# A change to a kernel

A Trainium2 kernel in Tile. Each change is traced through the code before it is run; then its result is given, and at the end why.

## The inputs

From the reference program:

~~~python
kernel_name = 'mk_seq_postln_d1_jaxref_r4_0c7530'
_drawn_inputs = setup_inputs
def setup_inputs(seed: int=0):
    np.random.seed(seed)
    _w = jnp.asarray
    def _L0_attn_setup():
        import jax, jax.numpy as jnp
        import numpy as np
        B, T, D = (1, 1024, 256)
        H, KD, VD = (16, 64, 64)
        MIN_THETA, MAX_THETA = (1.0, 10000.0)
        def _sin_cos(t, d, dtype):
            half = d // 2
            p = jnp.arange(half, dtype=dtype) / (half - 1)
            thetas = MIN_THETA * (MAX_THETA / MIN_THETA) ** p
            pos = jnp.arange(t, dtype=dtype)[:, None] / thetas[None, :]
            return (jnp.sin(pos), jnp.cos(pos))
        def _rope(x, sin, cos):
            d = x.shape[-1] // 2
            x_hi, x_lo = (x[..., :d], x[..., d:])
            y_lo = x_lo * cos + x_hi * sin
            y_hi = x_hi * cos - x_lo * sin
            return jnp.concatenate([y_lo, y_hi], axis=-1)
        key = jax.random.key(seed)
        k0, k1, k2 = jax.random.split(key, 3)
        x = jax.random.normal(k0, (B, T, D), dtype=jnp.float32)
        W_in = jax.random.normal(k1, ((2 * KD + VD) * H, D), dtype=jnp.float32) * 0.02
        b_in = jnp.zeros(((2 * KD + VD) * H,), dtype=jnp.float32)
        W_out = jax.random.normal(k2, (D, H * VD), dtype=jnp.float32) * 0.02
        b_out = jnp.zeros((D,), dtype=jnp.float32)
        return {'x': x, 'W_in': W_in, 'b_in': b_in, 'W_out': W_out, 'b_out': b_out}
    _L0_attn_in = _L0_attn_setup()
    def _L0_ffn_setup():
        import jax, jax.numpy as jnp
        import numpy as np
        N_EXPERTS = 16
        TOP_K = int(N_EXPERTS * 0.2)
        EPS = 1e-12
        key = jax.random.key(seed)
        ks = jax.random.split(key, 6)
        B, T, D, H, E = (4, 256, 256, 512, N_EXPERTS)
        x = jax.random.normal(ks[0], (B, T, D), dtype=jnp.float32)
        gate = jax.random.normal(ks[1], (D, E), dtype=jnp.float32)
        W1 = jax.random.normal(ks[2], (E, D, H), dtype=jnp.float32) * (1.0 / np.sqrt(D))
        b1 = jax.random.normal(ks[3], (E, H), dtype=jnp.float32) * 0.02
        W2 = jax.random.normal(ks[4], (E, H, D), dtype=jnp.float32) * (1.0 / np.sqrt(H))
        b2 = jax.random.normal(ks[5], (E, D), dtype=jnp.float32) * 0.02
        return {'x': x, 'gate': gate, 'W1': W1, 'b1': b1, 'W2': W2, 'b2': b2}
    _L0_ffn_in = _L0_ffn_setup()
    _d = {'L0_attn_x': _L0_attn_in['x'], 'L0_attn_W_in': _L0_attn_in['W_in'], 'L0_attn_b_in': _L0_attn_in['b_in'], 'L0_attn_W_out': _L0_attn_in['W_out'], 'L0_attn_b_out': _L0_attn_in['b_out'], 'L0_ffn_gate': _L0_ffn_in['gate'], 'L0_ffn_W1': _L0_ffn_in['W1'], 'L0_ffn_b1': _L0_ffn_in['b1'], 'L0_ffn_W2': _L0_ffn_in['W2'], 'L0_ffn_b2': _L0_ffn_in['b2']}
    _x0 = _d['L0_attn_x']
    _d['L0_attn_x'] = jax.random.normal(jax.random.fold_in(jax.random.key(seed), 1), (4, 1024, 256), dtype=_x0.dtype)
    del _x0
    return _d
def setup_inputs(seed=0):
    import zlib
    import numpy as np
    out = dict(_drawn_inputs(seed))
    spreads = {'L0_attn_b_in': (0.0, 0.1), 'L0_attn_b_out': (0.0, 0.1)}
    factors = {'L0_ffn_b1': 5.124, 'L0_ffn_b2': 3.541}
    for name, (base, spread) in spreads.items():
        noise = np.random.default_rng([zlib.crc32(name.encode()), seed]).standard_normal(out[name].shape)
        drawn = base * np.exp(spread * noise) if base else spread * noise
        out[name] = jnp.asarray(drawn.astype(out[name].dtype))
    for name, factor in factors.items():
        out[name] = (out[name] * factor).astype(out[name].dtype)
    return out
~~~

## The kernel

This version passes the check below. Parts that the changes do not touch are left out, as marked.

~~~python
from contextlib import ExitStack, nullcontext
import numpy as np
import concourse.bass as bass
import concourse.tile as tile
from concourse import mybir
from concourse._compat import with_exitstack
from concourse.bass import ds, ts
from concourse.masks import make_causal_mask, make_identity
FP = mybir.dt.float32
I32 = mybir.dt.int32
AF = mybir.ActivationFunctionType
ALU = mybir.AluOpType
AX = mybir.AxisListType
PSUM = bass.MemoryType.PSUM
SYNC = mybir.DependencyInfo(mybir.DependencyClass.Sync, mybir.DependencyReason.DATA)
NO_SYNC = mybir.DependencyInfo(mybir.DependencyClass.NoSync, mybir.DependencyReason.DATA)
P = 128
B, T, D = 4, 1024, 256
H, KD = 16, 64
NP = H // 2
HF = H * KD
DC = D // P
TC = T // P
NG = T // 512
NT = B * T
E, TOPK, FF = 16, 3, 512
FC = FF // P
NTC = NT // P
NTB = NT // 512
LN_EPS = 1e-5
GATE_EPS = 1e-12
BIG = 1e30
S_BITS = 8
S = 1 << S_BITS
SH = S // P
REG = NT // S
NBLK = E * (REG + 1) + 1
DX = D + 8
ID, GT, RK = D, D + 2, D + 5
# ... lines 40 to 42 left out
NHALF = (TOPK * NT + E * (P - 1)) // P - TOPK * NT // P
NHUSUAL = E // 2
NUSUAL = NL1 + NL2 + NHUSUAL
# ... lines 46 to 48 left out
WROW = B2_AT + D
SCALE = -0.125
DVE, ACT, PE = "dve", "act", "pe"
ALONE = ("bn_stats", "bn_aggr", "tensor_reduce", "reciprocal")
class Later:
    def __init__(self, engine, kind, todo, keep=lambda i: i):
        self.engine, self.kind, self.todo, self.keep = engine, kind, todo, keep
    def __getattr__(self, name):
        op = getattr(self.engine, name)
        def later(*args, **kw):
            n = max(int(np.prod(a.shape[1:])) for a in args if hasattr(a, "shape"))
            if self.kind == ACT:
                us = 0.15 + n / 1200
            elif name.startswith("bn"):
                us = 0.07 + n / 960
            else:
                us = 0.18 + n / (360 if name == "tensor_tensor_scan" else 960)
            self.todo.append(
                (self.kind, us, name in ALONE, lambda: self.keep(op(*args, **kw)))
            )
        return later
def layernorm(dve, act, pool, acc, n, eps_t):
    stats = pool.tile([P, n, 6], FP, tag="ln_stats", name="ln_stats", bufs=1)
    mv = pool.tile([P, n, 2], FP, tag="ln_mv", name="ln_mv", bufs=1)
    rstd = pool.tile([P, n], FP, tag="ln_rstd", name="ln_rstd", bufs=1)
    off = pool.tile([P, n], FP, tag="ln_off", name="ln_off", bufs=1)
# ... lines 75 to 86 left out
def attention(
    tc, ap_, ident, eps_t, zero, router, sums, v_d,
    x, xT, w_qk, w_v, b_qk, b_v, w_outT, b_out, cos_t, sin_t,
):
    nc = tc.nc
    with ExitStack() as ctx:
        def pool(name, bufs, **kw):
            return ctx.enter_context(tc.tile_pool(name=name, bufs=bufs, **kw))
# ... lines 95 to 112 left out
        def load_x(b, g):
            xts[b, g] = xp.tile([P, DC, 512], FP, tag="xT", name="xT")
            return nc.sync.dma_start(out=xts[b, g], in_=xT_v[b, :, :, ts(g, 512)])
        def load_acc(b):
            accs[b] = ap_.tile([P, TC, DX], FP, tag="acc", name="acc")
            late(nc.sync.dma_start(out=accs[b][:, :, :D], in_=x_v[b]))
        wqk, wv, wo = {}, {}, {}
        def load_qk(n):
            wqk[n] = wp.tile([P, DC, 2, P], FP, tag="wqk", name="wqk")
            return nc.sync.dma_start(out=wqk[n], in_=w_qk[n % NP])
        def load_v(n):
            wv[n] = wp.tile([P, DC, 2 * P], FP, tag="wv", name="wv")
            return nc.sync.dma_start(out=wv[n], in_=w_v[n % NP // 2])
        def load_o(n):
            wo[n] = wop.tile([P, D], FP, tag="wo", name="wo")
            return nc.sync.dma_start(out=wo[n], in_=w_outT[ts(n % NP, P)])
# ... lines 129 to 131 left out
        bqk = cp.tile([P, 2, NP], FP, tag="bqk")
        bv = cp.tile([P, NP], FP, tag="bv")
        cos = rp.tile([P, T], FP, tag="cos")
        sin = rp.tile([P, T], FP, tag="sin")
# ... lines 136 to 140 left out
        mask = cp.tile([P, 512], FP, tag="mask")
        nc.gpsimd.memset(mask[:, : 512 - P], 0.0)
        make_causal_mask(nc, mask[:, 512 - P :], BIG / SCALE)
        bo = cp.tile([P, D], FP, tag="bo")
        def load_rest():
            late(nc.sync.dma_start(out=bv, in_=b_v))
            late(nc.sync.dma_start(out=bo, in_=b_out.partition_broadcast(P)))
            load_acc(0)
        def load_router(dve):
            router.start(late, dve)
            for d in sums:
                late(nc.sync.dma_start(
                    out=d[NT:].rearrange("(p h) d -> p (h d)", p=P), in_=zero
                ))
        def residual(b, h):
            a = accs[b][:, ts(h, TC // 2), :D]
            after(nc.gpsimd.tensor_tensor(
                a, a, bo.unsqueeze(1).to_broadcast([P, TC // 2, D]), ALU.add,
            ), "divide")
        def store_x(b):
            nc.sync.dma_start(
                out=sums[0][ds(b * T, T)].rearrange("(c p) d -> p c d", p=P),
                in_=accs[b][:, :, :D],
            )
            late(nc.sync.dma_start(
                out=sums[1][ds(b * T, T)].rearrange("(p c) d -> p (c d)", p=P)
                .rearrange("p (k n) -> p k n", n=512),
                in_=zero.unsqueeze(1).to_broadcast([P, T * D // (P * 512), 512]),
            ))
        def normalise(b, small):
            layernorm(nc.vector, nc.scalar, small, accs[b], TC, eps_t)
            store_x(b)
        todo, spare, first, scatters = [], [], [], []
        def fill(kind, us, alone=False, port=0.0):
            t = 0.0
            while True:
                q = todo if todo and todo[0][0] == kind else spare if kind == DVE else []
                if not q:
                    break
                _, cost, single, go = q[0]
                start = t if single else max(t, port)
                if start + cost / 2 >= us or (alone and not single):
                    break
                t = start + cost
                q.pop(0)
                go()
        def behind_exp(i):
            return after(i, "exp")
        def scatter(k):
            for _ in range(min(k, len(scatters))):
                scatters.pop(0)()
        def batch_done(b):
            dve = Later(nc.vector, DVE, todo)
            layernorm(dve, Later(nc.scalar, ACT, todo, behind_exp), sp, accs[b], TC, eps_t)
            todo.append((ACT, 0.0, False, lambda: store_x(b)))
            rows = router.batch(b, accs[b], ps_s, "s", ps_s, "s", todo, behind_exp)
            todo.append((DVE, 0.0, True, lambda: scatters.extend(rows)))
            if b == B - 3:
                todo.append((DVE, 0.0, True, lambda: first.extend(
                    router.sure_list(Later(nc.vector, DVE, spare), 0, NL0)
                )))
        rot = {}
        raws, swps = {}, {}
        def project(n, i, g, kind=None):
            b, p = divmod(n, NP)
            if i == 0:
                half = rot[n, 0, g] = qkp.tile([P, 512], FP, tag=f"rotq{g}", name="rotq")
                part = raw = qkp.tile([P, 512], FP, tag="rawq", name="rawq")
                whole = True
            else:
                whole = (n, 1) in rot
                if not whole:
                    rot[n, 1] = qkp.tile([P, T], FP, tag="rotk", name="rotk")
                    raws[n] = qkp.tile([P, T], FP, tag="rawk", name="rawk", bufs=1)
                half, raw = rot[n, 1][:, ts(g, 512)], raws[n]
                part = raw[:, ts(g, 512)]
            ps = ps_s.tile([P, 512], FP, tag="s", name="pp")
# ... lines 218 to 230 left out
            if whole:
                if i == 0:
                    swp = swps[n, 0, g] = qkp.tile([P, 512], FP, tag="swq", name="swq")
                else:
                    swp = swps[n, 1] = qkp.tile([P, T], FP, tag="swk", name="swk", bufs=1)
                for r in range(4):
                    nc.sync.dma_start(out=swp[ts(r, 32), :], in_=raw[ts(r ^ 1, 32), :])
        def rotate(n, i, g=None):
            key = (n, i) if i else (n, i, g)
            swp, res = swps.pop(key), rot[key]
            eng = nc.vector if n == 0 and i else nc.gpsimd
            first = eng.tensor_tensor(
                swp, swp, cos if i else cos[:, ts(g, 512)], ALU.mult
            )
            if "divide" in order:
                after(first, "divide")
            eng.tensor_tensor(res, res, swp, ALU.add)
        def values(n, cc):
            b = n // NP
            v = vp.tile([P, 2, 2, P], FP, tag="v", name="v")
            ps = ps_s.tile([P, 2, 2 * P], FP, tag="s", name="vv")
# ... lines 252 to 259 left out
            if n // 2 not in vds:
                vds[n // 2] = v_d.tile([NG, 2, 32, 2, 4, 2 * P], FP, tag="v_d", name="v_d")
# ... lines 262 to 267 left out
        def spread(n, g, c=None):
            vr = vrp.tile([P, 16 if c is None else 8, P], FP, tag=f"v{g}{c}", name="vr")
            vrs[n, g, c] = vr
            v = vds[n // 2][g, n % 2]
            if c is not None:
                v = v[:, c : c + 1]
            for a in range(4):
                late(nc.sync.dma_start(out=vr[ts(a, 32)], in_=v.rearrange("q c k d -> q (c k d)")))
        probs = {}
        def scores(n, qcs, kind=None):
            k = rot[n, 1]
            parts = []
            for hh in range(2):
                pr = pp.tile([P, T], FP, tag="p", name="p")
# ... lines 282 to 285 left out
            for qc in qcs:
                w = (qc + 1) * P
                for k0 in range(0, w, 512):
                    n_k = min(512, w - k0)
                    for hh in range(2):
                        if qcs == (1, 0) and qc == 0:
                            s = parts[hh][4][:, 2 * P :]
                        else:
                            s = ps_s.tile([P, 512], FP, tag="s", name="s")
                        parts.append((qc, hh, k0, n_k, s))
                        nc.tensor.matmul(
                            s[:, :n_k], lhsT=rot[n, 0, qc // 4][ts(hh, KD), ts(qc % 4, P)],
# ... lines 298 to 300 left out
            for qc, hh, k0, n_k, s in parts:
                last = k0 + n_k == (qc + 1) * P
                m = sp.tile([P, 1], FP, tag=f"nmax{hh}", name="nmax")
# ... lines 304 to 313 left out
                if last:
                    pr = probs[n, qc, hh]
                    if hh == 0:
                        rsum = sp.tile([P, 2], FP, tag="rsum", name="rsum")
                        ends.append((qc, rsum))
                    order["exp"] = nc.scalar.activation(
                        pr, pr, AF.Exp, bias=m, scale=-1.0, accum_out=rsum[:, hh : hh + 1]
                    )
            return ends
        order = {}
        def after(i, kind):
            tc.add_manual_dep(i.ins, order[kind].ins.name, NO_SYNC, reason="issue order")
            return i
        def divide(n, ends, kind):
            for qc, rsum in ends:
                rinv = sp.tile([P, 2], FP, tag="rinv", name="rinv")
                order["inverse"] = after(nc.vector.reciprocal(rinv, rsum), kind)
                for hh in range(2):
                    pr = probs[n, qc, hh]
                    order["divide"] = router.behind = nc.gpsimd.tensor_scalar(
                        pr, pr, rinv[:, hh : hh + 1], 1.0, ALU.mult, ALU.mult
                    )
        turned = {}
        def turn(n, i, hh, h, kind):
            if n not in turned:
                turned[n] = (
                    tp.tile([P, 2, 4, 29, 32], FP, tag="first", name="t_first"),
                    tp.tile([P, 2, 4, 13, 32], FP, tag="last", name="t_last"),
                )
            n_j = min(4, i + 1 - 4 * h)
            order["turn"] = router.on_dve = after(nc.vector.transpose(
                turned[n][h][:, hh, :, ds(i - 4 * h, n_j, step=7 - 4 * h), :],
                probs[n, i, hh][:, ds(512 * h, n_j * P)].rearrange("p (j u q) -> p u j q", u=4, q=32),
            ), kind)
        st = {}
        def product(n, j):
            if j == TC - 1:
                st[n] = [ps_y.tile([P, 512], FP, tag="y", name="y_ps") for _ in range(4)]
# ... lines 352 to 355 left out
            for u in range(4):
                for hh in range(2):
                    for a in range(4):
                        if j == TC - 1 and a < u:
                            continue
                        nc.tensor.matmul(
                            st[n][a][ts(hh, KD), ds(32 * j, 32 * (TC - j))],
                            lhsT=v[ts(a, 32), c * 8 + 2 * u + jh % 2, ts(hh, KD)],
                            rhs=t[ts(a, 32), hh, u, ds(at, TC - j), :],
                            start=(j == TC - 1 and u == 0), stop=(j == 0 and u == 3),
                            skip_group_check=True,
                        )
        def close(n):
            p = n % NP
            yT = yp.tile([P, TC, 4, 32], FP, tag="yT")
            for a, y in enumerate(st.pop(n)):
                nc.scalar.activation(
                    yT[:, :, a, :], y[:, : 2 * P].rearrange("p (i q) -> p i q", q=32),
                    AF.Identity, bias=bv[:, p : p + 1],
                )
            st[n] = yT.rearrange("p i a q -> p (i a q)")
        def out(n, h):
            ps = ps_s.tile([P, 2, D], FP, tag="s", name="oo")
            for v in range(2):
                nc.tensor.matmul(
                    ps[:, v, :], lhsT=st[n][:, ts(2 * h + v, P)], rhs=wo[n],
                    start=True, stop=True,
                )
            return accs[n // NP][:, ds(2 * h, 2), :D], ps
        chunks = [(7,), (6,), (5,), (4,), (3, 2), (1, 0)]
        n_slots = len(chunks)
        n_pairs = B * NP
        for i, g in ((1, 0), (1, 1), (0, 1), (0, 0)):
            project(0, i, g)
# ... lines 390 to 394 left out
        def one_of(n):
            return 0 <= n < n_pairs
        with tc.manual_schedule(engines={mybir.EngineType.PE, mybir.EngineType.DVE}):
            for n in range(n_pairs + 2):
# ... lines 399 to 401 left out
                for k in range(n_slots):
                    here, before, ahead = (one_of(n + i) for i in (0, -1, 1))
                    part, ends, last = None, [], "scores"
                    if before:
                        scatter(1 if k == 0 else 2 if k == 2 and here else 0)
                        if k == 0:
                            fill(ACT, 4.0)
                    if k == 2:
                        fill(DVE, 2.2, port=0.9)
                        fill(ACT, 4.0)
                    if k == 1:
                        fill(DVE, 0.7, True)
                    if here:
                        ends = scores(n, chunks[k])
                    m, kk = divmod(n * n_slots + k - 2, n_slots)
                    rows = [(qc, h) for h in (1, 0) for qc in chunks[kk] if qc >= 4 * h]
                    def turns(last):
                        qc, h = rows.pop(0)
                        for hh in range(2 if one_of(m) else 0):
                            turn(m, qc, hh, h, last)
                            last = "turn"
                        return last
                    if k == 2:
                        last = turns(last)
                    if k == 5:
                        fill(DVE, 0.6, True)
                    if k in (2, 5) and ahead:
                        project(n + 1, 0, int(k == 2), last)
                        last = "part"
                    if k == 2 and before:
                        product(n - 1, 0)
                        close(n - 1)
                    if k in (3, 4) and here:
                        product(n, 10 - k)
                    if k in (0, 3, 4, 5) and one_of(n - 1 - (k == 0)):
                        part = out(n - 1 - (k == 0), (k - 3) % 4 if k else 3)
                    if k in (3, 5):
                        fill(PE, 0.5 if k == 3 else 2.7)
                    if k == 5 and here:
                        product(n, 5)
                    if k != 2:
                        last = turns(last)
                    if k == 0 and ahead:
                        project(n + 1, 1, 0, last)
                        last = "part"
                    if part:
                        a, ps = part
                        order["sum"] = after(nc.vector.tensor_tensor(a, ps, a, ALU.add), last)
                        last = "sum"
                    if k == 2:
                        fill(DVE, 0.8)
                    while rows:
                        last = turns(last)
                    if k == 1 and ahead:
                        project(n + 1, 1, 1, last)
                        fill(PE, 1.0)
                        last = "part"
                    if k == 5 and here:
                        scatter(1)
                    if n == n_pairs and k > 3:
                        fill(DVE, 9.0)
                    divide(n, ends, last)
                    if k in (3, 4) and n == n_pairs - 1:
                        scatter(2)
                    if k == 0 and one_of(n + 2) and n % 2 == 0:
                        late(load_v(n + 2))
                    if k == 0 and one_of(n):
                        spread(n, 1, 1)
                    if k == 1 and one_of(n):
                        late(load_o(n))
                        spread(n, 1, 0)
                        if one_of(n + 2):
                            late(load_qk(n + 2))
                    if k == 4 and one_of(n):
                        spread(n, 0)
                    if ahead:
                        if k == 2:
                            rotate(n + 1, 1)
                        elif k == 3:
                            rotate(n + 1, 0, 1)
                    if k == 0 and one_of(n):
                        rotate(n, 0, 0)
                    if k < 2 and before:
                        product(n - 1, 4 - 2 * k)
                        product(n - 1, 3 - 2 * k)
                    m = n + 2 - n % 2
                    if k in (3, 4) and one_of(m):
                        values(m, 2 * (n % 2) + k - 3)
                    if k in (1, 2) and n == 0:
                        values(0, k - 1)
                    if k in (0, 4):
                        if n < 2 and k == 4 * (1 - n):
                            residual(0, n)
                    if p == 0 and 0 < b < B and k in (0, 2):
                        residual(b, k // 2)
                    if k == 0 and p == 1 and 0 < b < B:
                        batch_done(b - 1)
                if b + 1 < B:
                    if p == NP - 1:
                        load_acc(b + 1)
                    if p == 4:
                        late(load_x(b + 1, 0))
                    if p == 6:
                        late(load_x(b + 1, 1))
            while todo:
                fill(todo[0][0], BIG)
            assert not spare
        return first, accs[B - 1], scatters, lambda small: normalise(B - 1, small)
class Router:
    def __init__(self, tc, ctx, ident, given, xs):
        self.tc, self.nc = tc, tc.nc
        self.ident, self.given, self.xs = ident, given, xs
        self.done = None
        self.kp = ctx.enter_context(tc.tile_pool(name="r_keep", bufs=1))
        self.rp = ctx.enter_context(tc.tile_pool(name="r_tmp", bufs=1))
    def start(self, late, dve):
        nc = self.nc
        def const(name, shape, pool=self.kp):
            a = self.given[name]
            t = pool.tile(shape, FP, tag=name, name=name)
            late(nc.sync.dma_start(out=t, in_=a.partition_broadcast(P) if len(a.shape) == 1 else a))
            return t
        c = self.consts = {
            "rank": const("rank", [P, E]),
            "base": const("base", [P, E]),
            "tile": const("tile", [P, NL2]),
            "tok": const("tok", [P, NTC]),
            "tri": const("tri", [P, P]),
        }
        self.gate_sb = self.kp.tile([P, DC, E], FP, tag="gate", name="gate_sb")
        late(nc.sync.dma_start(
            out=self.gate_sb, in_=self.given["gate"].rearrange("(c p) e -> p c e", p=P)
        ))
        c["ones"] = self.kp.tile([P, P], FP, tag="ones", name="ones")
        dve.memset(c["ones"], 1.0)
        c["base_blk"] = self.kp.tile([P, E], FP, tag="base_blk", name="base_blk")
        dve.tensor_scalar_mul(c["base_blk"], c["base"], 1.0 / S)
        self.at = self.kp.tile([P, E], FP, tag="at", name="at")
        dve.tensor_copy(self.at, c["base"])
        self.zeros = self.kp.tile([P, E * TC], FP, tag="zeros", name="zeros")
        dve.memset(self.zeros, 0.0)
        late(nc.sync.dma_start(out=self.xs[(NBLK - 1) * S :], in_=self.given["pad"]))
    def batch(self, b, acc, ps_t, t_tag, ps_p, p_tag, todo, keep=lambda i: i):
        nc, rp, kp, tc = self.nc, self.rp, self.kp, self.tc
        full = [P, TC, E]
        lg = rp.tile(full, FP, tag="lg", name="lg")
        st = {}
        def last(i):
            st["last"] = i
            return i
        dve, act = Later(nc.vector, DVE, todo, last), Later(nc.scalar, ACT, todo, keep)
        def bc(t):
            return t.unsqueeze(2).to_broadcast(full)
        def turn(tb):
            t = rp.tile([P, DC, 512], FP, tag="x2T", name="x2T")
            for c in range(DC):
                ps = ps_t.tile([P, 512], FP, tag=t_tag, name="x2_ps")
                for u in range(4):
                    nc.tensor.transpose(ps[:, ts(u, P)], acc[:, tb * 4 + u, ts(c, P)], self.ident)
                keep(nc.scalar.copy(t[:, c, :], ps))
            st["x2T"] = t
        def logits(tb):
            ps = ps_p.tile([P, 4, E], FP, tag=p_tag, name="lg_ps")
            for u in range(4):
                for c in range(DC):
                    nc.tensor.matmul(
                        ps[:, u, :], lhsT=st["x2T"][:, c, ts(u, P)], rhs=self.gate_sb[:, c, :],
                        start=(c == 0), stop=(c == DC - 1),
                    )
            keep(nc.scalar.copy(lg[:, ts(tb, 4), :], ps))
        tot = rp.tile([P, E, TC], FP, tag="tot", name="tot")
        slot = rp.tile(full, FP, tag="slot", name="slot")
        picks = rp.tile(full, FP, tag="picks", name="picks")
        def count():
            ps = ps_p.tile([P, 2, TC, E], FP, tag=p_tag, name="cnt_ps")
            for i, k in enumerate(("tri", "ones")):
                nc.tensor.matmul(
                    ps[:, i, :, :], lhsT=self.consts[k], rhs=picks, start=True, stop=True
                )
            keep(nc.scalar.copy(tot, ps[:, 1, :, :].rearrange("p c e -> p e c")))
            keep(nc.scalar.copy(slot, ps[:, 0, :, :]))
        def pe(us, go):
            todo.append((PE, us, False, go))
        pe(0.9, lambda: turn(0))
        pe(1.8, lambda: logits(0))
        pe(0.9, lambda: turn(1))
        pe(1.8, lambda: logits(1))
        top = rp.tile([P, TOPK, TC], FP, tag="top", name="top")
        dve.tensor_reduce(top[:, 0, :], lg, AX.X, ALU.max)
        dve.tensor_tensor(lg, lg, bc(top[:, 0, :]), ALU.subtract)
        pr = rp.tile(full, FP, tag="pr", name="pr")
        act.activation(pr, lg, AF.Exp)
        gr = rp.tile([P, TOPK, TC], FP, tag="gr", name="gr")
        s = rp.tile([P, TC], FP, tag="s", name="s")
        hots = rp.tile([P, TOPK, TC, E], FP, tag="hots", name="hots")
# ... lines 597 to 602 left out
                dve.tensor_reduce(top[:, r, :], lg, AX.X, ALU.max)
                dve.tensor_tensor(hot, lg, bc(top[:, r, :]), ALU.is_equal)
                dve.tensor_tensor(hot, hot, rank_b, ALU.mult)
            dve.tensor_reduce(best, hot, AX.X, ALU.max)
            dve.tensor_tensor(hot, rank_b, bc(best), ALU.is_equal)
            if r < TOPK - 1:
                dve.scalar_tensor_tensor(lg, hot, -3e38, lg, ALU.mult, ALU.add)
            if r == 0:
                dve.memset(gr[:, 0, :], 1.0)
                dve.tensor_reduce(s, pr, AX.X, ALU.add)
                dve.reciprocal(s, s)
            else:
                dve.tensor_tensor(picks, hots[:, 0] if r == 1 else picks, hot, ALU.add)
        act.activation(gr[:, 1:, :], top[:, 1:, :], AF.Exp)
        pe(0.5, count)
        by = s.unsqueeze(1).to_broadcast([P, TOPK, TC])
        dve.tensor_tensor(gr, gr, by, ALU.mult)
        dve.tensor_tensor(s, gr[:, 0, :], gr[:, 1, :], ALU.add)
        dve.tensor_tensor(s, s, gr[:, 2, :], ALU.add)
        dve.tensor_scalar_max(s, s, GATE_EPS)
        dve.reciprocal(s, s)
        dve.tensor_tensor(
            acc[:, :, GT : GT + TOPK].rearrange("p c r -> p r c"), gr, by, ALU.mult
        )
        def number():
            before = st["last"]
            last(nc.vector.tensor_copy(
                acc[:, :, ID:GT],
                self.consts["tok"][:, ts(b, TC)].unsqueeze(2).to_broadcast([P, TC, GT - ID]),
            ))
            tc.add_manual_dep(st["last"].ins, before.ins.name, NO_SYNC, reason="issue order")
        todo.append((DVE, 0.2, True, number))
        flat = pr.rearrange("p c e -> p (c e)")
        upto = flat.rearrange("p (e c) -> p e c", e=E)
        dve.tensor_tensor_scan(
            flat, tot.rearrange("p e c -> p (e c)"), self.zeros,
            0.0, ALU.add, ALU.add,
        )
        dve.tensor_tensor(tot, upto, tot, ALU.subtract)
        shift = rp.tile([P, E], FP, tag="shift", name="shift")
        dve.tensor_tensor(shift, self.at, tot[:, :, 0], ALU.subtract)
        dve.tensor_tensor(tot, tot, shift.unsqueeze(2).to_broadcast([P, E, TC]), ALU.add)
        dve.tensor_tensor(self.at, upto[:, :, TC - 1], shift, ALU.add)
        dve.tensor_tensor(slot, slot, tot.rearrange("p e c -> p c e"), ALU.add)
        slots = rp.tile([P, TOPK, TC], I32, tag="slots", name="slots")
        mine = rp.tile([P, TOPK, TC, E], FP, tag="mine", name="mine")
        dve.tensor_tensor(
            mine, hots, slot.unsqueeze(1).to_broadcast([P, TOPK, TC, E]), ALU.mult
        )
        dve.tensor_reduce(top, mine, AX.X, ALU.add)
        dve.tensor_copy(slots, top)
        st["slots"] = slots
        def scatter(c, r):
            i = nc.gpsimd.indirect_dma_start(
                out=self.xs,
                out_offset=bass.IndirectOffsetOnAxis(ap=st["slots"][:, r, c : c + 1], axis=0),
                in_=acc[:, c, :], in_offset=None,
            )
            self.apart(i, f"scatter{b}", "two tokens of an expert have two rows")
            tc.add_manual_dep(
                i.ins, self.behind.ins.name, NO_SYNC, reason="issue order"
            )
            return i
        return [lambda c=c, r=r: scatter(c, r) for c in range(TC) for r in range(TOPK)]
    def apart(self, i, group, reason):
        self.tc.declare_no_dep(i.ins, group=group, reason=reason)
        self.tc.add_to_no_dep_group(group, i.ins)
    def count(self, dve):
        cnt = self.rp.tile([P, E], FP, tag="cnt", name="cnt")
        dve.tensor_tensor(cnt, self.at, self.consts["base"], ALU.subtract)
        return cnt
    def blocks(self, dve, cnt, tag, bits=S_BITS):
        i = self.rp.tile([P, E], I32, tag="int", name="int")
        dve.tensor_copy(i, cnt)
        dve.tensor_scalar(
            i, i, bits, bits, ALU.logical_shift_right, ALU.logical_shift_left
        )
        out = self.kp.tile([P, E], FP, tag=tag, name=tag)
        dve.tensor_copy(out, i)
        dve.tensor_scalar_mul(out, out, 1.0 / (1 << bits))
        return out
    def upto(self, dve, n, tag):
        g = n.shape[1]
        incl = self.kp.tile([P, g], FP, tag=tag + "i", name=tag + "i")
        dve.tensor_tensor_scan(incl, n, self.zeros[:, :g], 0.0, ALU.add, ALU.add)
        excl = self.kp.tile([P, g], FP, tag=tag + "e", name=tag + "e")
        dve.tensor_tensor(excl, incl, n, ALU.subtract)
        return incl, excl
    def tiles(self, dve, k, n_tiles, start, incl, excl, q):
        rp, kp = self.rp, self.kp
        g, n_blk = start.shape[1], NBLK * S // q
        full = [P, n_tiles, g]
        step = rp.tile([P, 2 * E], FP, tag="step", name="step")[:, :g]
        dve.tensor_tensor(step, start, excl, ALU.subtract)
        rise = rp.tile([P, 2 * E], FP, tag="rise", name="rise")[:, :g]
        dve.tensor_tensor(rise[:, : g - 1], step[:, 1:], step[:, : g - 1], ALU.subtract)
        dve.tensor_scalar(
            rise[:, g - 1 :], step[:, g - 1 :], -1.0, 4.0 * n_blk, ALU.mult, ALU.add
        )
        tile_n = self.consts["tile"][:, :n_tiles]
        le = rp.tile([P, NL2, 2 * E], FP, tag="le", name="le")[:, :n_tiles, :g]
        dve.tensor_tensor(
            le, incl.unsqueeze(1).to_broadcast(full), tile_n.unsqueeze(2).to_broadcast(full),
            ALU.is_le,
        )
        et = rp.tile([P, NL2], FP, tag="et", name="et")[:, :n_tiles]
        dve.tensor_reduce(et, le, AX.X, ALU.add)
        dve.tensor_scalar_min(et, et, float(g - 1))
        if g > E:
            over = rp.tile([P, NL2], FP, tag="over", name="over")[:, :n_tiles]
            dve.tensor_scalar(over, et, float(E), -float(E), ALU.is_ge, ALU.mult)
            dve.tensor_tensor(et, et, over, ALU.add)
        expert = kp.tile([P, n_tiles], I32, tag=f"expert{k}", name=f"expert{k}")
        dve.tensor_copy(expert, et)
        rank = kp.tile([P, n_tiles], FP, tag=f"rank{k}", name=f"rank{k}")
        dve.tensor_scalar(rank, et, -1.0, float(E), ALU.mult, ALU.add)
        dve.tensor_tensor(le, le, rise.unsqueeze(1).to_broadcast(full), ALU.mult)
        blk = rp.tile([P, NL2], FP, tag="blk", name="blk")[:, :n_tiles]
        dve.tensor_reduce(blk, le, AX.X, ALU.add)
        dve.scalar_tensor_tensor(blk, blk, step[:, 0:1], tile_n, ALU.add, ALU.add)
        dve.tensor_scalar_min(blk, blk, float(n_blk - 1))
        block = kp.tile([P, n_tiles], I32, tag=f"block{k}", name=f"block{k}")
        dve.tensor_copy(block, blk)
        return expert, block, rank
    def ends(self, dve):
        i = self.kp.tile([P, E], I32, tag="ends", name="ends")
        dve.tensor_copy(i, self.at)
        def pad(e):
            v = self.nc.sync.value_load(i[0:1, e : e + 1], min_val=0, max_val=(NBLK - 2) * S)
            d = self.nc.sync.dma_start(out=self.xs[ds(v, S)], in_=self.given["pad"])
            self.apart(d, f"scatter{B - 1}", "the rows behind an expert's last")
        return [lambda e=e: pad(e) for e in range(E)]
    def taken(self, dve, excl, n, limit, tag):
        out = self.kp.tile([P, n.shape[1]], FP, tag=tag, name=tag)
        dve.tensor_scalar(out, excl, -1.0, float(limit), ALU.mult, ALU.add)
        dve.tensor_scalar_max(out, out, 0.0)
        dve.tensor_tensor(out, out, n, ALU.min)
        return out
    def sure_list(self, dve, k, limit):
        n = self.blocks(dve, self.count(dve), f"full{k}")
        start = self.consts["base_blk"]
        if self.done is not None:
            dve.tensor_tensor(n, n, self.done, ALU.subtract)
            start = self.kp.tile([P, E], FP, tag="from", name="from")
# ... lines 747 to 754 left out
    def second_lists(self, dve):
# ... lines 756 to 758 left out
        n = kp.tile([P, 2 * E], FP, tag="items", name="items")
        start = kp.tile([P, 2 * E], FP, tag="start", name="start")
        whole, odd = n[:, :E], n[:, E:]
# ... lines 762 to 773 left out
        dve.tensor_scalar_mul(whole, whole, float(SH))
        incl, excl = self.upto(dve, n, "s")
        self.used = kp.tile([P, 1], I32, tag="used", name="used")
        dve.tensor_copy(self.used, incl[:, 2 * E - 1 :])
        return wide, self.tiles(dve, 3, NHALF, start, incl, excl, P)
def moe(tc, router, first, late_rows, last_norm, acc, ident, eps_t, wall, xs, sums, out):
    nc = tc.nc
    with ExitStack() as ctx:
        def pool(name, bufs, **kw):
            return ctx.enter_context(
                tc.tile_pool(name=name, bufs=bufs, reuse_waits="tile", **kw)
            )
        xp = pool("m_x", 7)
        gp = pool("m_g", 8)
        wp = pool("m_w", 5)
        xgp = pool("m_xg", 2)
        hp = pool("m_h", 2)
        yp = pool("m_y", 8)
        op = pool("m_out", NTC // 4)
        sp = pool("m_small", 3)
        ps_t = pool("ps_t", 2, space=PSUM)
        ps_h = pool("ps_h", 3, space=PSUM)
        ps_o = pool("ps_o", 2, space=PSUM)
        ps_r = pool("ps_r", 1, space=PSUM)
        wall_v = wall.rearrange("(e p) r -> e p r", p=P)
        st = {}
        lists = [first, None, None, None]
        order = [(0, i) for i in range(NL0)] + [(1, i) for i in range(NL1 - NL0)]
        n_first = NL2 - 3 * NHUSUAL
        order += [(2, i) for i in range(n_first)]
        for i in range(NHUSUAL):
            order += [(2, n_first + 3 * i + u) for u in range(3)] + [(3, i)]
        order += [(3, i) for i in range(NHUSUAL, NHALF)]
        def of(t):
            k, i = order[t]
            return lists[k], i
        def halves(t):
            return 1 if order[t][0] == 3 else SH
        def sums_of(t):
            return sums[1 if NUSUAL - 6 <= t < NUSUAL else t % 2]
        def behind(i):
            tc.add_manual_dep(i.ins, router.behind.ins.name, NO_SYNC, reason="issue order")
            router.behind = i
            return i
        rows_v = {
            1: xs.rearrange("(k p) d -> k p d", p=P),
            SH: xs.rearrange("(k p h) d -> k p (h d)", p=P, h=SH),
        }
        def load(t):
            (expert, block, _), i = of(t)
            nh = halves(t)
            x = xp.tile([P, SH, DX], FP, tag="x", name="x")
            k = nc.sync.value_load(
                block[0:1, i : i + 1], min_val=0, max_val=NBLK * SH // nh - 1
            )
            d = nc.sync.dma_start(
                out=x[:, :nh].rearrange("p h d -> p (h d)"),
                in_=rows_v[nh][ds(k, 1)].rearrange("o p r -> (o p) r"),
            )
            if t < NL0:
                router.apart(d, f"scatter{B - 2}", "whole blocks of the earlier batches")
            if t < NL1:
                router.apart(d, f"scatter{B - 1}", "whole blocks of the earlier batches")
            w = wp.tile([P, WROW], FP, tag="w", name="w")
            e = nc.sync.value_load(expert[0:1, i : i + 1], min_val=0, max_val=E - 1)
            nc.sync.dma_start(out=w, in_=wall_v[ds(e, 1)].rearrange("o p r -> (o p) r"))
            st[t] = [x, w]
        def turn(t):
            (_, _, rank), i = of(t)
            x, nh = st[t][0], halves(t)
            ps = ps_t.tile([P, DC, S], FP, tag="t")
            for c in range(DC):
                for h in range(nh):
                    nc.tensor.transpose(ps[:, c, ts(h, P)], x[:, h, ts(c, P)], ident)
            xg = xgp.tile([P, DC, S], FP, tag="xg")
            with in_turn(t < NUSUAL):
                small(t, xg, ps)
        def in_turn(usual=True):
            return tc.issue_after(router.on_dve.ins) if usual else nullcontext()
        def small(t, xg, ps):
            (_, _, rank), i = of(t)
            x, nh = st[t][0], halves(t)
            st["turned"] = nc.vector.tensor_copy(xg[:, :, : nh * P], ps[:, :, : nh * P])
            ids = gp.tile([P, SH], I32, tag="ids", name="ids")
            nc.vector.tensor_copy(ids[:, :nh], x[:, :nh, ID])
            mine = gp.tile([P, SH, TOPK], FP, tag="mine", name="mine")
            nc.vector.tensor_scalar(
                mine[:, :nh], x[:, :nh, RK : RK + TOPK], rank[:, i : i + 1], 1.0,
                ALU.is_equal, ALU.mult,
            )
            nc.vector.tensor_tensor(
                mine[:, :nh], mine[:, :nh], x[:, :nh, GT : GT + TOPK], ALU.mult
            )
            gates = gp.tile([P, SH], FP, tag="gates", name="gates")
            nc.vector.tensor_reduce(gates[:, :nh], mine[:, :nh], AX.X, ALU.add)
            st[t] += [xg, ids, gates]
        def hidden(t):
            _, w, xg, _, _ = st[t]
            n = halves(t) * P
            hid = hp.tile([P, FC, S], FP, tag="hid")
            per = 512 // n
            for f0 in range(0, FC, per):
                ps = ps_h.tile([P, per, n], FP, tag="h")
                for f in range(f0, f0 + per):
                    for c in range(DC):
                        nc.tensor.matmul(
                            ps[:, f - f0, :], lhsT=w[:, ds(c * FF + f * P, P)], rhs=xg[:, c, :n],
                            start=(c == 0), stop=(c == DC - 1),
                        )
                for f in range(f0, f0 + per):
                    nc.scalar.activation(
                        hid[:, f, :n], ps[:, f - f0, :], AF.Relu, bias=w[:, ds(B1_AT + f, 1)]
                    )
            st[t].append(hid)
        def expert_out(t):
            _, w, _, ids, gates, hid = st.pop(t)
            nh = halves(t)
            ps = ps_o.tile([P, SH, D], FP, tag="o")
            for h in range(nh):
# ... lines 893 to 897 left out
            y = yp.tile([P, SH, D], FP, tag="y")
# ... lines 899 to 903 left out
            for h in range(nh):
                router.on_dve = nc.vector.tensor_scalar(
                    y[:, h, :], y[:, h, :], gates[:, h : h + 1], 1.0, ALU.mult, ALU.mult
                )
            for h in range(nh):
# ... lines 909 to 912 left out
                if before is not None:
                    tc.declare_no_dep(
                        s.ins, before.ins, reason="an expert has a token once: other rows"
                    )
                before = s
                if late_rows:
                    rows_of_last_but_one(3)
                elif spread_rows and t >= 5:
                    spread_rows.pop(0)()
        todo = []
        spread_rows = router.batch(B - 1, acc, ps_t, "t", ps_r, "r", todo)
        def steps(k):
            while todo and (todo[0][0] != PE or k > 0):
                kind, _, _, go = todo.pop(0)
                k -= kind == PE
                go()
        side = {1: [lambda: steps(1)], 2: [lambda: steps(2)], 3: [lambda: steps(1)], 5: [lambda: steps(1)]}
        def row():
            spread_rows.pop(0)()
        def rows_of_last_but_one(k, wait=False):
            for _ in range(min(k, len(late_rows))):
                i = late_rows.pop(0)()
                if wait:
                    tc.add_manual_dep(
                        i.ins, st["turned"].ins.name, SYNC, reason="apart from the rows before"
                    )
        def more_sure():
            with in_turn():
                lists[1] = router.sure_list(nc.vector, 1, NL1 - NL0)
        def second():
            lists[2:] = router.second_lists(nc.vector)
        for t in range(6, 14):
            side[t] = [row]
        side[9].append(second)
        side[0] = [lambda: rows_of_last_but_one(2, True)]
        side[4] = [lambda: rows_of_last_but_one(len(late_rows))]
        side[2].append(more_sure)
        ends = []
        for t in range(8, 16):
            side.setdefault(t, []).append(
                lambda: [ends.pop(0)() for _ in range(2)] if ends or ends.extend(router.ends(nc.vector)) is None else 0
            )
        sums_v = [s[:NT].rearrange("(p c) d -> p c d", p=P) for s in sums]
        out_v = out.rearrange("b t d -> (b t) d").rearrange("(p c) d -> p c d", p=P)
        n_k = NTC // 4
        res = [op.tile([P, 4, D], FP, tag="r", name="res") for _ in range(n_k)]
        def first_sums():
            for k, r in enumerate(res):
                nc.sync.dma_start(out=r, in_=sums_v[0][:, ts(k, 4), :])
        side[NUSUAL - 4] = [first_sums]
        def run(t0, t1, begun=lambda: None):
# ... lines 964 to 982 left out
        run(0, NUSUAL, lambda: last_norm(sp))
        used = nc.values_load(router.used[0:1, 0:1], min_val=0, max_val=NHALF)
        with tc.If(used > NHUSUAL):
            run(NUSUAL, len(order))
            first_sums()
        def statistics(k):
            more = op.tile([P, 4, D], FP, tag="more", name="more")
# ... lines 990 to 992 left out
            stats = sp.tile([P, 4, 6], FP, tag="o_stats", name="o_stats")
            mv = sp.tile([P, 4, 2], FP, tag="o_mv", name="o_mv")
# ... lines 995 to 998 left out
            rstd = sp.tile([P, 4], FP, tag="o_rstd", name="o_rstd")
            nc.scalar.activation(rstd, mv[:, :, 1], AF.Sqrt, bias=eps_t)
            rstds.append(rstd)
            mvs.append(mv)
        def scale(k):
            r, rstd, mv = res[k], rstds[k], mvs[k]
            nc.vector.reciprocal(rstd, rstd)
            off = sp.tile([P, 4], FP, tag="o_off", name="o_off")
            nc.vector.scalar_tensor_tensor(off, mv[:, :, 0], -1.0, rstd, ALU.mult, ALU.mult)
            for i in range(4):
                nc.scalar.activation(
                    r[:, i, :], r[:, i, :], AF.Identity,
                    bias=off[:, i : i + 1], scale=rstd[:, i : i + 1],
                )
            nc.sync.dma_start(out=out_v[:, ts(k, 4), :], in_=r)
        with tc.manual_schedule(engines={mybir.EngineType.DVE, mybir.EngineType.Activation}):
# ... lines 1015 to 1023 left out
):
    nc = tc.nc
    cp = ctx.enter_context(tc.tile_pool(name="const", bufs=1))
    ap_ = ctx.enter_context(tc.tile_pool(name="acc", bufs=3))
    ident = cp.tile([P, P], FP, tag="ident")
    make_identity(nc, ident)
    eps_t = cp.tile([P, 1], FP, tag="eps")
    nc.vector.memset(eps_t, LN_EPS)
    zero = cp.tile([P, 512], FP, tag="zero")
    nc.gpsimd.memset(zero, 0.0)
    dp = ctx.enter_context(tc.tile_pool(name="dram", bufs=1, space=bass.MemoryType.DRAM))
    sums = [dp.tile([NT + S, D], FP, tag=f"sums{i}", name=f"sums{i}") for i in range(2)]
    xs = dp.tile([NBLK * S, DX], FP, tag="xs", name="xs")
    v_d = ctx.enter_context(tc.tile_pool(name="v_dram", bufs=2, space=bass.MemoryType.DRAM))
# ... lines 1038 to 1040 left out
    }
    router = Router(tc, ctx, ident, given, xs)
    first, acc, late_rows, last_norm = attention(
        tc, ap_, ident, eps_t, zero, router, sums, v_d,
        x, xT, w_qk, w_v, b_qk, b_v, w_outT, b_out, cos_t, sin_t,
    )
    moe(tc, router, first, late_rows, last_norm, acc, ident, eps_t, wall, xs, sums, out)
def rope_tables():
    half = KD // 2
    p = np.arange(half, dtype=np.float32) / np.float32(half - 1)
    thetas = np.float32(1.0) * np.float32(10000.0) ** p
    pos = np.arange(T, dtype=np.float32)[:, None] / thetas[None, :]
    sin, cos = np.sin(pos).T, np.cos(pos).T
    return (
        np.ascontiguousarray(np.concatenate([cos] * 4), dtype=np.float32),
        np.ascontiguousarray(np.concatenate([sin, -sin] * 2), dtype=np.float32),
    )
def expert_rows(w1, b1, w2, b2):
    rows = [
        w1.reshape(E, DC, P, FF).transpose(0, 2, 1, 3).reshape(E, P, DC * FF),
        w2.reshape(E, FC, P, D).transpose(0, 2, 1, 3).reshape(E, P, FC * D),
        b1.reshape(E, FC, P).transpose(0, 2, 1),
        np.broadcast_to(b2[:, None, :], (E, P, D)),
    ]
    return np.concatenate(rows, axis=2).reshape(E * P, WROW)
def kernel(**inputs):
    import concourse.bacc as bacc
# ... lines 1068 to 1097 left out
    for name, a in given.items():
        a = np.ascontiguousarray(a)
        arrays[f"in_{name}_dram"] = a
        args.append(
            nc.dram_tensor(f"in_{name}_dram", a.shape, mybir.dt.from_np(a.dtype), kind="ExternalInput").ap()
        )
    args.append(nc.dram_tensor("out_0_dram", (B, T, D), FP, kind="ExternalOutput").ap())
# ... lines 1105 to 1109 left out
~~~

## The check

Each version is built for the chip and then run in the instruction-level simulator with its race detector on. The run must end, and the outputs must be finite and agree with the reference within bounds. A version can fail by a data race, a semaphore race, a deadlock, NaN or inf, wrong values, a read of memory that it has not written, or a refusal by the build. The simulator fills memory that was never written with NaN and refuses most reads of bytes that still belong to an earlier tile. Tile gives a tile its slot at its first write; tiles of one tag take their slots in the order in which the code first writes them, while other ready work may be reordered; a deadlock over slots is found when the kernel is built.

## Change 1, to the kernel above

~~~diff
--- before.py
+++ after.py
@@ -460,6 +460,8 @@
                         scatter(1)
                     if n == n_pairs and k > 3:
                         fill(DVE, 9.0)
+                    if n > n_pairs and k == 0:
+                        scatter(4)
                     divide(n, ends, last)
                     if k in (3, 4) and n == n_pairs - 1:
                         scatter(2)
@@ -512,6 +514,7 @@
         self.tc, self.nc = tc, tc.nc
         self.ident, self.given, self.xs = ident, given, xs
         self.done = None
+        self.scattered = [[] for _ in range(B)]
         self.kp = ctx.enter_context(tc.tile_pool(name="r_keep", bufs=1))
         self.rp = ctx.enter_context(tc.tile_pool(name="r_tmp", bufs=1))
     def start(self, late, dve):
@@ -659,6 +662,7 @@
                 in_=acc[:, c, :], in_offset=None,
             )
             self.apart(i, f"scatter{b}", "two tokens of an expert have two rows")
+            self.scattered[b].append(i)
             tc.add_manual_dep(
                 i.ins, self.behind.ins.name, NO_SYNC, reason="issue order"
             )
@@ -830,6 +834,9 @@
                 out=x[:, :nh].rearrange("p h d -> p (h d)"),
                 in_=rows_v[nh][ds(k, 1)].rearrange("o p r -> (o p) r"),
             )
+            if t == 0:
+                for row in router.scattered[B - 3]:
+                    tc.add_manual_dep(d.ins, row.ins.name, SYNC, reason="rows of earlier batches")
             if t < NL0:
                 router.apart(d, f"scatter{B - 2}", "whole blocks of the earlier batches")
             if t < NL1:
~~~

### Trace

1. The hunks.
- Hunk 1: `scatter(4)` at `n > n_pairs and k == 0`. It pops four closures from `scatters` inside the attention loop; they read `acc` and `slots` and write `xs`.
- Hunk 2: `self.scattered`, four Python lists, no device state.
- Hunk 3: each traced scatter instruction is appended to `scattered[b]`.
- Hunk 4: `load(0)`'s read of `xs` gets SYNC edges on every entry of `scattered[1]` (B - 3 = 1).

2. When hunk 1 fires. n_pairs = 32 and n runs 0..33, so only at n = 33, k = 0. There `here` = one_of(33), `before` = one_of(32) and `ahead` are all false. `ends` is empty, so `divide` emits nothing and `router.behind` remains the last divide of n = 31.

3. Which rows are in `scatters`? The lines setting b and p are left out; the printed uses fit b, p = divmod(n, 8). `batch_done(b - 1)` then runs at n = 9, 17, 25 for batches 0, 1, 2, each giving TC × TOPK = 24 rows once `todo` reaches `scatters.extend(rows)`. A full n pops 1 (k = 0), 2 (k = 2) and 1 (k = 5), so 4. The last pops: n = 31 gives 4 + 2 + 2 = 8, n = 32 gives 1 (k = 0 only, `here` false), n = 33 gave none before. How many remain depends on how fast `fill` drains. `min(k, len(scatters))` bounds the pop, and an empty list makes the hunk do nothing. Rows enter the list only after the closures writing `slots` and the gates of `acc` have run, as `extend` is queued behind them in `todo`. So each scatter is traced after its writers and Tile sees the read-after-write.

4. Do the four scatters gain new neighbours? They move from moe (`rows_of_last_but_one`) to the end of attention, in the same FIFO order. At n = 33, k = 0, `part = out(31, 3)` and its sum touch `accs[3]`, while the scatters read `accs[2]` (or `accs[1]`). These are different tiles of tag "acc" with `bufs=3`. `slots` has one buffer in `r_tmp`. Batch 3's `slots` is first written in moe and must wait for the readers of batch 2's; earlier readers release it sooner, so no slot cycle arises. The NoSync edge points to a divide traced earlier, a backward edge.

5. Does a shorter `late_rows` break moe? `rows_of_last_but_one` uses `min(k, len(late_rows))`. The `wait=True` edge on `st["turned"]` goes to whichever two rows are popped in `side[0]`, now later rows. Its reason, "apart from the rows before", is spacing. The scatters write rows of `xs` that are distinct by slot number, within group `scatter2`, and `turned` writes `xg`, which no scatter touches. With `late_rows` empty sooner, `expert_out` takes `elif spread_rows and t >= 5`, which cannot fire before t = 5. `side[4]` already emptied `late_rows` by then, so the popping of `spread_rows` is unchanged and `row()` for t = 6..13 finds the same count.

6. The first loads against batch 2's scatters. `load(t)` for t < NL0 calls `router.apart(d, f"scatter{B - 2}", ...)`, so it is exempt from group `scatter2`. Could this exemption leave load(0) unordered against batch 1's scatters? A tracker that holds only recent writers of `xs` would see more batch 2 writes between batch 1's rows and the load. If batch 2 rows were already traced in attention, four more do not change the kind of history. Hunk 4 now orders load(0) explicitly after each batch 1 scatter traced by then. Batch 1's rows, extended after n = 17, sit ahead of batch 2's in the FIFO, so all 24 are likely in `scattered[1]`. The blocks read come from `sure_list(..., 0, NL0)`, counted after batch 1, whole blocks only, so batch 2's writes land behind them. Later loads issue on the same SP queue; the DMA page of the Trainium skill states that a DMA's semaphore wait happens on the issuing sequencer before dispatch, so any load issued after load(0) is also held.

7. Can the SYNC edges deadlock? Each runs from a moe instruction to an attention instruction traced earlier. Batch 1's scatters depend on `accs[1]`, `slots` and divides, none of which waits on `load(0)`. The call form `add_manual_dep(d.ins, row.ins.name, SYNC, ...)` matches the one in `rows_of_last_but_one`, and `i` is the instruction object returned by `indirect_dma_start`. The edges cross from the `manual_schedule` region to code outside it; that region covers PE and DVE only, while these are Pool and SP instructions. How the builder folds 24 DMA waits into semaphore waits is not printed.

8. Left out: `run` and parts of `sure_list` and `expert_out`; the verdict does not rest on them.

9. Weighing. No tile, shape or operand is new. The change moves up to four scatters earlier and adds waits. The riskiest access is `load(0)` reading `xs` beside the scatters. It is closed for batch 1 by the new `add_manual_dep(..., SYNC, ...)` and for batch 2 by `router.apart(d, f"scatter{B - 2}", ...)` over disjoint rows. A residual race or builder refusal is possible but unsupported by printed lines. The forecast is a pass.

Verdict before the run: it passes the check (chance of passing: 85 in 100).

### Result

The version passed the check. It also gave the right result on a Trainium2 chip.

## Why change 1 passed

A near version failed with a data race:

~~~text
RaceCondition: Single-core race (core 0)
READ(xs_74) without proper synchronization with prior op WRITE(xs_74) that updates DMASW2_49 to 80, but this READ only waited on DMASW2_49 >= 64. Both are SDMA packets (numbered per (queue, engine) ring, over the whole run, in the order their producers registered them): prior is packet #34 on SWDGE queue 0 (qPoolDynamic) engine 4; current is packets on HWDGE queue of SP (qSPDynamicHW) engines 0,1,2,3,4,5,6,7,8,9,10,11,12,13,14,15 (#1013 on engine 0): different DMA queues, and nothing but a waited semaphore orders packets across queues. Remedy: wait the earlier DMA's semaphore before issuing th [cut]
[cut]
~~~

From that version to this one:

~~~diff
--- before.py
+++ after.py
@@ -515,4 +515,5 @@
         self.ident, self.given, self.xs = ident, given, xs
         self.done = None
+        self.scattered = [[] for _ in range(B)]
         self.kp = ctx.enter_context(tc.tile_pool(name="r_keep", bufs=1))
         self.rp = ctx.enter_context(tc.tile_pool(name="r_tmp", bufs=1))
@@ -662,4 +663,5 @@
             )
             self.apart(i, f"scatter{b}", "two tokens of an expert have two rows")
+            self.scattered[b].append(i)
             tc.add_manual_dep(
                 i.ins, self.behind.ins.name, NO_SYNC, reason="issue order"
@@ -833,4 +835,7 @@
                 in_=rows_v[nh][ds(k, 1)].rearrange("o p r -> (o p) r"),
             )
+            if t == 0:
+                for row in router.scattered[B - 3]:
+                    tc.add_manual_dep(d.ins, row.ins.name, SYNC, reason="rows of earlier batches")
             if t < NL0:
                 router.apart(d, f"scatter{B - 2}", "whole blocks of the earlier batches")
~~~

The weak place is `load(0)`, whose SP-queue DMA reads `xs` after the GpSimd-queue scatters have written it. `router.apart` exempts each scatter from the others of its batch, and exempts the load from `scatter2` and `scatter3`. Batch 1's rows, which `sure_list(..., 0, NL0)` counts into the first blocks, still have to land first.

The near version has `scatter(4)` but not the explicit edges, and it raced. A read on `qSPDynamicHW` waited `DMASW2_49 >= 64`, while a write on `qPoolDynamic` takes that semaphore to 80, one DMA increment of 16 further. The message names no batch, but the edges that removed the race run only from batch 1's scatters to `load(0)`, so the pair is a batch 1 scatter and `load(0)` or a load issued behind it.

The rule stands in the message, as it puts it for different DMA queues: "nothing but a waited semaphore orders packets across queues"; the Trainium skill, "DMA: Bandwidth & Descriptors", likewise tells authors to wait on the first DMA's completion semaphore before issuing a DMA that reads what it wrote. The loop `for row in router.scattered[B - 3]` with `SYNC` supplies that wait for every batch 1 row traced by then.

The original kernel has the same load without these edges. There the waits generated for its schedule likely reached the last batch 1 scatter, and moving up to four batch 2 scatters likely shifted them; the builder's part is not printed. The chip run also gave the right result.

The trace in hindsight. The forecast was right. Step 6 decided it by naming the SYNC edges on `load(0)` as the closure for batch 1.

Step 6 is false in "four more do not change the kind of history": with `scatter(4)` and no edges the read waited for 64 against 80 and raced, so the edges are required. Batch 1's rows stand ahead of batch 2's in the FIFO.

Step 3 guessed `divmod(n, 8)` from left-out lines; step 5 rested on the left-out `run`. The result settles step 7's doubt: the 24 edges build and run.

To carry over. When indirect scatters are moved in a kernel whose later loads of the same DRAM tile carry `declare_no_dep` exemptions, check that the load still has a completion wait that covers every scatter whose rows it reads, because a wait that covered them under the old order may stop short.
